# A change to a kernel

A Trainium2 kernel in Tile for eight cores. Each change is traced through the code before it is run; then its result is given, and at the end why.

## The inputs

From the reference program:

~~~python
kernel_name = 'mk_early_fusion_d1_tok_img768_r4_2cabc1'
~~~

The reference program's inputs, by name, type and shape, before any split over the cores:

~~~text
x: bfloat16 [8, 3, 96, 96]
txt: bfloat16 [8, 512, 192]
L0_tok_W: bfloat16 [192, 768]
L0_tok_b: bfloat16 [192]
L0_attn_Wq: bfloat16 [192, 192]
L0_attn_Wk: bfloat16 [192, 192]
L0_attn_Wv: bfloat16 [192, 192]
L0_attn_Wo: bfloat16 [192, 192]
L0_attn_gammas: bfloat16 [3]
L0_attn_gn_weight: bfloat16 [192]
L0_attn_gn_bias: bfloat16 [192]
L0_ffn_router_w: bfloat16 [16, 192]
L0_ffn_w1: bfloat16 [192, 3072]
L0_ffn_w2: bfloat16 [3072, 192]
~~~

## The kernel

This version passes the check below.

~~~python
import numpy as np
import ml_dtypes
from concourse import bass, mybir
from concourse.libnrt import get_dma_mask_from_physical, logical_to_physical_core_id, PhysicalAddress
BF = mybir.dt.bfloat16
F32 = mybir.dt.float32
AF = mybir.ActivationFunctionType
OP = mybir.AluOpType
AX = mybir.AxisListType
L = 548
NB = 5
D = 192
NW = 24
NP = 36
EPS = 1e-5
CA = 384
PS = bass.MemoryType.PSUM
def input_shard_spec():
    ax = ("core_a", "core_b", "hbm")
    return {"x": (ax, None, None, None), "txt": (ax, None, None)}
def _expert(w):
    return w if w < 8 else 8 + (w - 8) // 2
def kernel(tc, ins, outs):
    nc = tc.nc
    V, S, G, T, SP = nc.vector, nc.scalar, nc.gpsimd, nc.tensor, nc.sync
    out = outs[0]
    x = ins["x"]
    with (
        tc.tile_pool(name="const", bufs=1) as cp,
        tc.tile_pool(name="sb", bufs=3) as sb,
        tc.tile_pool(name="sbT", bufs=8) as sbT,
        tc.tile_pool(name="psS", bufs=3, space=PS) as psS,
        tc.tile_pool(name="psT", bufs=2, space=PS) as psT,
        tc.tile_pool(name="psO", bufs=1, space=PS) as psO,
        tc.tile_pool(name="psY", bufs=1, space=PS) as psY,
        tc.tile_pool(name="psX", bufs=1, space=PS) as psX,
    ):
        def bank(pool, dt=F32):
            return pool.tile([128, 512 if dt == F32 else 1024], dt, name="bank")
        ntmp = [0]
        def tmp(dt=F32):
            ntmp[0] += 1
            return bank((psO, psY)[ntmp[0] % 2], dt)
        def order(inst, prev):
            tc.add_manual_dep(inst.ins, prev.ins.name,
                              mybir.DependencyInfo(mybir.DependencyClass.NoSync, mybir.DependencyReason.DATA),
                              reason="order")
        ident = cp.tile([128, 128], BF, name="ident")
        h = cp.tile([128, NB, D], BF, name="h")
        wqk = cp.tile([128, 3, D], BF, name="wqk")
        wst = cp.tile([96, 2, 2, D], BF, name="wst")
        wtok = cp.tile([96, 2, 768], BF, name="wtok")
        patch = cp.tile([128, 768], BF, name="patch")
        patchT = cp.tile([128, 6, 128], BF, name="patchT")
        bb = cp.tile([NP, D], BF, name="bb")
        gam = cp.tile([128, 3], BF, name="gam")
        gnp = cp.tile([96, 2, 2], BF, name="gnp")
        rw = cp.tile([16, D], BF, name="rw")
        w1 = cp.tile([96, 2, 3072], BF, name="w1")
        w2 = cp.tile([128, NW, D], BF, name="w2")
        dist = cp.tile([128, L], F32, name="dist")
        dec = cp.tile([128, 3, L], F32, name="dec")
        sel = cp.tile([96, 2, 2, 96], BF, name="sel")
        vmask = cp.tile([128, 4, 128], BF, name="vmask")
        vone = cp.tile([128, 3 * 65], F32, name="vone")
        hd = lambda t: (96 * t + np.arange(96)) // 64
        sel_np = np.zeros((96, 2, 2, 96), np.float32)
        for t in range(2):
            for u in range(2):
                sel_np[:, t, u, :] = hd(t)[:, None] == hd(u)[None, :]
        vm_np = np.zeros((128, 4, 128), np.float32)
        for b in range(4):
            for i in range(5):
                if b < i:
                    vm_np[:, b, 36 + i] = 1.0
        vo_np = np.zeros((128, 3, 65), np.float32)
        vo_np[0:36, :, 64] = 1.0
        sel_d = nc.inline_tensor(sel_np.reshape(96, -1).astype(ml_dtypes.bfloat16), name="sel_c")
        vm_d = nc.inline_tensor(vm_np.reshape(128, -1).astype(ml_dtypes.bfloat16), name="vm_c")
        vo_d = nc.inline_tensor(vo_np.reshape(128, -1), name="vo_c")
        def wload(eng, k, name):
            eng.dma_start(out=wst[:, k, :, :], in_=ins[name][:, :].rearrange("(z p) d -> p z d", p=96))
        def xload(eng, i, c):
            eng.dma_start(out=patch[6 * i:6 * i + 6, 256 * c:256 * c + 256].rearrange("j (r q) -> j r q", r=16),
                          in_=x[0, c, 16 * i:16 * i + 16, :].rearrange("r (j q) -> j r q", q=16))
        S.preload_act_table_set("natural_log_exp_and_others")
        SP.dma_start(out=h[:, 0:4, :], in_=ins["txt"][0, :, :].rearrange("(p s) d -> p s d", s=4))
        SP.dma_start(out=wqk[:, 0, :], in_=ins["L0_attn_Wq"][0:128, :])
        SP.dma_start(out=wqk[:, 1, :], in_=ins["L0_attn_Wk"][0:128, :])
        SP.dma_start(out=wqk[0:64, 2, :], in_=ins["L0_attn_Wq"][128:192, :])
        SP.dma_start(out=wqk[64:128, 2, :], in_=ins["L0_attn_Wk"][128:192, :])
        wload(SP, 0, "L0_attn_Wv")
        S.dma_start(out=wtok[:], in_=ins["L0_tok_W"][:, :].rearrange("(z p) d -> p z d", p=96))
        G.memset(ident[:], 1.0)
        G.affine_select(out=ident[:], in_=ident[:], pattern=[[-1, 128]], compare_op=OP.is_equal,
                        fill=0.0, base=0, channel_multiplier=1)
        G.dma_start(out=gam[:], in_=ins["L0_attn_gammas"][:].partition_broadcast(128))
        G.iota(dist[:], pattern=[[1, L]], base=0, channel_multiplier=-1, allow_small_or_imprecise_dtypes=True)
        V.memset(patch[:], 0.0)
        V.memset(h[:, 4, :], 0.0)
        for n, (i, c) in enumerate([(i, c) for i in range(6) for c in range(3)]):
            xload(G if n % 5 in (1, 3) else SP, i, c)
        SP.dma_start(out=vmask[:].rearrange("p b c -> p (b c)"), in_=vm_d[:, :])
        SP.dma_start(out=bb[:], in_=ins["L0_tok_b"][:].partition_broadcast(NP))
        SP.dma_start(out=vone[:], in_=vo_d[:, :])
        wload(SP, 1, "L0_attn_Wo")
        SP.dma_start(out=rw[:], in_=ins["L0_ffn_router_w"][:, :])
        SP.dma_start(out=gnp[:, 0, :], in_=ins["L0_attn_gn_weight"][:].rearrange("(t p) -> p t", p=96))
        SP.dma_start(out=gnp[:, 1, :], in_=ins["L0_attn_gn_bias"][:].rearrange("(t p) -> p t", p=96))
        SP.dma_start(out=sel[:].rearrange("p a b c -> p (a b c)"), in_=sel_d[:, :])
        SP.dma_start(out=w1[:], in_=ins["L0_ffn_w1"][:, :].rearrange("(t p) w -> p t w", p=96))
        SP.dma_start(out=w2[:, 0:8, :], in_=ins["L0_ffn_w2"][0:1024, :].rearrange("(b p) d -> p b d", p=128))
        SP.dma_start(out=w2[:, 8:24, :].rearrange("p (b s) d -> p b s d", s=2),
                     in_=ins["L0_ffn_w2"][1024:3072, :].rearrange("(b p s) d -> p b s d", p=128, s=2))
        wT = cp.tile([96, 2, 576], BF, name="wT")
        woT = cp.tile([96, 2, D], BF, name="woT")
        rwT = cp.tile([96, 2, 16], BF, name="rwT")
        wtokT = cp.tile([128, 6, D], BF, name="wtokT")
        xn = cp.tile([128, NB, D], BF, name="xn")
        xnT = cp.tile([96, 2, 640], BF, name="xnT")
        qp = [cp.tile([128, 640], BF, name=f"qp{k}") for k in range(3)]
        kA = cp.tile([128, L], BF, name="kA")
        kB = cp.tile([128, L], BF, name="kB")
        va = cp.tile([128, NB, 3, 65], BF, name="va")
        wvp = cp.tile([96, 2, 3, 65], BF, name="wvp")
        lng = cp.tile([128, 3], F32, name="lng")
        epsb = cp.tile([128, 1], F32, name="epsb")
        onesm = cp.tile([128, 2], BF, name="onesm")
        oT = cp.tile([97, 2, 640], BF, name="oT")
        V.memset(epsb[:], EPS)
        V.memset(qp[0][64:128, :], 0.0)
        V.memset(qp[1][0:64, :], 0.0)
        V.memset(qp[2][0:64, :], 0.0)
        V.memset(qp[0][0:64, L:640], 0.0)
        V.memset(qp[1][64:128, L:640], 0.0)
        V.memset(qp[2][64:128, L:640], 0.0)
        V.memset(xnT[:, :, L:640], 0.0)
        G.memset(va[:, 0:4, :, 64:65], 1.0)
        G.memset(patchT[:], 0.0)
        G.memset(wvp[:, :, :, 64:65], 0.0)
        G.memset(onesm[:], 1.0)
        G.memset(onesm[:, 1:2], 0.0)
        G.memset(onesm[0:NP, 1:2], 1.0)
        wd = [L - 128 * i for i in range(NB)]
        sd = [cp.tile([128, 3, wd[i] + 5], F32, name=f"sd{i}") for i in range(NB)]
        pw = [128 * (4 - i) + 128 for i in range(NB)]
        P = [cp.tile([128, 3, pw[i]], BF, name=f"P{i}") for i in range(NB)]
        for i in (3, 2, 1, 0, 4):
            G.memset(sd[i][:, :, wd[i]:wd[i] + 5], -1e30)
            if i:
                G.memset(sd[i][:, :, wd[i] + i:wd[i] + i + 1], 0.0)
            G.memset(P[i][:, :, wd[i] + 5:pw[i]], 0.0)
        st = cp.tile([128, NB, 6], F32, name="st")
        mv = cp.tile([128, NB, 2], F32, name="mv")
        rs = cp.tile([128, NB], F32, name="rs")
        def ln_stats(src, blocks, st, mv, rs):
            for b in blocks:
                V.bn_stats(out=st[:, b, :], in_=src(b))
                V.bn_aggr(out=mv[:, b, :], in_=st[:, b, :])
            b0, b1 = blocks[0], blocks[-1] + 1
            S.activation(out=rs[:, b0:b1], in_=mv[:, b0:b1, 1], func=AF.Ln, bias=epsb[:, 0:1])
            return S.activation(out=rs[:, b0:b1], in_=rs[:, b0:b1], func=AF.Exp, scale=-0.5)
        def ln_apply(eng, src, dst, b, mv, rs):
            return eng.tensor_scalar(out=dst[:, b, :], in0=src(b), scalar1=mv[:, b, 0:1], scalar2=rs[:, b:b + 1],
                              op0=OP.subtract, op1=OP.mult)
        hb = lambda b: h[:, b, :]
        rexp = ln_stats(hb, [0, 1, 2, 3], st, mv, rs)
        for t in range(2):
            pt = bank(psS, BF)
            for k in range(3):
                T.transpose(out=pt[0:96, 128 * k:128 * k + 128], in_=wqk[:, k, 96 * t:96 * t + 96], identity=ident[:])
            S.copy(out=wT[:, t, 0:384], in_=pt[0:96, 0:384])
        pt = tmp(BF)
        for t in range(2):
            for z in range(2):
                T.transpose(out=pt[0:96, 192 * t + 96 * z:192 * t + 96 * z + 96], in_=wst[:, 0, z, 96 * t:96 * t + 96],
                            identity=ident[0:96, 0:96])
        wvev = S.copy(out=wT[:, :, 384:576], in_=pt[0:96, 0:384].rearrange("d (t c) -> d t c", t=2))
        for b in range(4):
            lapply = ln_apply(V, hb, xn, b, mv, rs)
        for t in range(2):
            pt = bank(psT, BF)
            for b in range(4):
                xtr = T.transpose(out=pt[0:96, 128 * b:128 * b + 128], in_=xn[:, b, 96 * t:96 * t + 96], identity=ident[:])
            last_x = (V.tensor_copy if t else S.copy)(out=xnT[:, t, NP:L].rearrange("d (p s) -> d s p", s=4),
                                                      in_=pt[0:96, 0:512].rearrange("d (s p) -> d s p", s=4))
            if t == 0:
                xev = last_x
        for z in range(2):
            pt = tmp(BF)
            for k in range(3):
                for t in range(2):
                    order(T.transpose(out=pt[:, 192 * k + 96 * t:192 * k + 96 * t + 96],
                                      in_=wtok[:, t, 128 * (3 * z + k):128 * (3 * z + k) + 128],
                                      identity=ident[0:96, 0:96]), xtr)
            order(V.tensor_copy(out=wtokT[:, 3 * z:3 * z + 3, :], in_=pt[:, 0:576].rearrange("p (k d) -> p k d", k=3)), last_x)
        order(V.tensor_scalar(out=lng[:], in0=gam[:], scalar1=1e-18, scalar2=None, op0=OP.max), lapply)
        order(S.activation(out=lng[:], in_=lng[:], func=AF.Ln), wvev)
        for hh in range(3):
            order(S.activation(out=dec[:, hh, :], in_=dist[:], func=AF.Exp, scale=lng[:, hh:hh + 1]), xev)
        G.affine_select(out=dec[:, :, 0:128], in_=dec[:, :, 0:128], pattern=[[0, 3], [1, 128]], compare_op=OP.is_ge,
                        fill=0.0, base=0, channel_multiplier=-1)
        def qk(c0, c1):
            n = c1 - c0
            for g in range(3):
                pq = bank(psS) if n > 64 else tmp()
                for t in range(2):
                    T.matmul(out=pq[:, 0:n], lhsT=wT[:, t, 128 * g:128 * g + 128], rhs=xnT[:, t, c0:c1], start=t == 0, stop=t == 1)
                if g == 0:
                    V.tensor_scalar(out=qp[0][0:64, c0:c1], in0=pq[0:64, 0:n], scalar1=0.125, scalar2=None, op0=OP.mult)
                    V.tensor_scalar(out=qp[1][64:128, c0:c1], in0=pq[64:128, 0:n], scalar1=0.125, scalar2=None, op0=OP.mult)
                elif g == 1:
                    S.copy(out=kA[:, c0:c1], in_=pq[:, 0:n])
                else:
                    S.copy(out=kB[:, c0:c1], in_=pq[:, 0:n])
                    S.mul(out=qp[2][64:128, c0:c1], in_=pq[0:64, 0:n], mul=0.125)
        def vblk(b):
            pv = tmp()
            for t in range(2):
                T.matmul(out=pv[:, 0:D], lhsT=xnT[:, t, 128 * b:128 * b + 128], rhs=wT[:, t, 384:576], start=t == 0, stop=t == 1)
            (V.tensor_copy if b % 2 else S.copy)(out=va[:, b, :, 0:64], in_=pv[:, 0:D].rearrange("p (h e) -> p h e", h=3))
        qk(NP, L)
        for b in (3, 2, 1):
            vblk(b)
        for t in range(2):
            G.tensor_copy(out=wvp[:, t, :, 0:64], in_=wT[:, t, 384:576].rearrange("p (h e) -> p h e", h=3))
        G.memset(oT[96:97, 1, :], 1.0)
        px = bank(psX)
        pt = bank(psT, BF)
        for k in range(6):
            T.transpose(out=pt[:, 128 * k:128 * k + 128], in_=patch[:, 128 * k:128 * k + 128], identity=ident[:])
        V.tensor_copy(out=patchT[:, :, 0:NP], in_=pt[:, 0:768].rearrange("p (k c) -> p k c", k=6)[:, :, 0:NP])
        pe = tmp()
        for k in range(6):
            T.matmul(out=pe[:, 0:D], lhsT=patchT[:, k, :], rhs=wtokT[:, k, :], start=k == 0, stop=k == 5)
        V.tensor_tensor(out=h[0:NP, 4, :], in0=pe[0:NP, 0:D], in1=bb[:], op=OP.add)
        ln_stats(hb, [4], st, mv, rs)
        ln_apply(V, hb, xn, 4, mv, rs)
        pt = tmp(BF)
        for t in range(2):
            T.transpose(out=pt[0:96, 128 * t:128 * t + 128], in_=xn[:, 4, 96 * t:96 * t + 96], identity=ident[:])
        S.copy(out=xnT[:, :, 0:NP], in_=pt[0:96, 0:256].rearrange("d (t c) -> d t c", t=2)[:, :, 0:NP])
        vblk(0)
        pv = tmp()
        for b in range(4):
            T.matmul(out=pv[:, 0:195], lhsT=vmask[:, b, :], rhs=va[:, b, :, :].rearrange("p h e -> p (h e)"),
                     start=b == 0, stop=False)
        for t in range(2):
            T.matmul(out=pv[:, 0:195], lhsT=xnT[:, t, 512:640], rhs=wvp[:, t, :, :].rearrange("p h e -> p (h e)"),
                     start=False, stop=t == 1)
        V.tensor_tensor(out=va[:, 4, :, :].rearrange("p h e -> p (h e)"), in0=pv[:, 0:195], in1=vone[:], op=OP.add)
        qk(0, NP)
        pt = tmp(BF)
        for t in range(2):
            for z in range(2):
                T.transpose(out=pt[0:96, 192 * t + 96 * z:192 * t + 96 * z + 96],
                            in_=wst[:, 1, z, 96 * t:96 * t + 96], identity=ident[0:96, 0:96])
        S.copy(out=woT[:], in_=pt[0:96, 0:384].rearrange("d (t c) -> d t c", t=2))
        pt = tmp(BF)
        for t in range(2):
            T.transpose(out=pt[0:96, 16 * t:16 * t + 16], in_=rw[:, 96 * t:96 * t + 96], identity=ident[0:16, 0:16])
        S.copy(out=rwT[:], in_=pt[0:96, 0:32].rearrange("d (t c) -> d t c", t=2))
        units = [(i, hh) for i in (3, 2, 1, 0, 4) for hh in range(3)]
        nms, pTs, pos = {}, {}, {}
        def stage_a(i, hh):
            w = wd[i]
            c0 = 128 * i
            if hh == 0:
                nms[i] = cp.tile([128, 4], F32, name=f"nm{i}")
            nm = nms[i]
            kk = kB if hh == 2 else kA
            parts = [(0, w)] if w <= 512 else [(0, 274), (274, w)]
            init = 0.0 if i else -3.0e38
            for z, (a0, a1) in enumerate(parts):
                sp_ = bank(psS)
                T.matmul(out=sp_[:, 0:a1 - a0], lhsT=qp[hh][:, c0:c0 + 128], rhs=kk[:, c0 + a0:c0 + a1], start=True, stop=True)
                k = hh if z == len(parts) - 1 else 3
                V.tensor_tensor_reduce(out=sd[i][:, hh, a0:a1], in0=sp_[:, 0:a1 - a0], in1=dec[:, hh, a0:a1], scale=1.0,
                                       scalar=init, op0=OP.mult, op1=OP.max, accum_out=nm[:, k:k + 1])
                init = nm[:, 3:4]
            V.tensor_scalar(out=nm[:, hh:hh + 1], in0=nm[:, hh:hh + 1], scalar1=-1.0, scalar2=None, op0=OP.mult)
            S.activation(out=P[i][:, hh, 0:w + 5], in_=sd[i][:, hh, :], func=AF.Exp, bias=nm[:, hh:hh + 1])
        def stage_b(i, hh):
            nj = NB - i
            pt = bank(psT, BF)
            for j in range(nj):
                T.transpose(out=pt[:, 128 * j:128 * j + 128], in_=P[i][:, hh, 128 * j:128 * j + 128], identity=ident[:])
            pT = sbT.tile([128, 640], BF, name="pT")
            (V.tensor_copy if hh == 1 else S.copy)(out=pT[:, 0:128 * nj], in_=pt[:, 0:128 * nj])
            pTs[i, hh] = pT
        def stage_c(i, hh):
            nj = NB - i
            if hh == 0:
                pos[i] = bank(psO)[:, 0:195].rearrange("p (h e) -> p h e", h=3)
            pov, pT = pos[i], pTs[i, hh]
            for j in range(nj):
                T.matmul(out=pov[:, hh, :], lhsT=pT[:, 128 * j:128 * j + 128], rhs=va[:, i + j, hh, :], start=j == 0, stop=j == nj - 1)
            if hh < 2:
                return
            c0 = 128 * i
            rc = sb.tile([128, 3], F32, name="rc")
            V.reciprocal(out=rc[:], in_=pov[:, :, 64])
            ob = sb.tile([128, D], BF, name="ob")
            V.tensor_tensor(out=ob[:].rearrange("p (h e) -> p h e", h=3), in0=pov[:, :, 0:64],
                            in1=rc[:].unsqueeze(2).broadcast_to([128, 3, 64]), op=OP.mult)
            oq = sb.tile([128, D], BF, name="oq")
            G.tensor_tensor(out=oq[:], in0=ob[:], in1=ob[:], op=OP.mult)
            ot = bank(psY, BF)[0:96, 0:256]
            for t in range(2):
                T.transpose(out=ot[:, 128 * t:128 * t + 128], in_=ob[:, 96 * t:96 * t + 96], identity=ident[:])
            S.copy(out=oT[0:96, :, c0:c0 + 128], in_=ot.rearrange("d (t c) -> d t c", t=2))
            mc = 1 if i == 4 else 0
            for k, src in enumerate((ob, oq)):
                for t in range(2):
                    T.matmul(out=px[0:96, 2 * t + k:2 * t + k + 1], lhsT=src[:, 96 * t:96 * t + 96], rhs=onesm[:, mc:mc + 1],
                             start=(i, k, t) == (units[0][0], 0, 0), stop=i == units[-1][0], skip_group_check=True)
        LOOK = 6
        for u in units[:LOOK]:
            stage_a(*u)
        for n, u in enumerate(units):
            if n + LOOK < len(units):
                stage_a(*units[n + LOOK])
            stage_b(*u)
            if n:
                stage_c(*units[n - 1])
        stage_c(*units[-1])
        xn2 = cp.tile([128, NB, D], BF, name="xn2")
        xn2T = cp.tile([96, 2, 640], BF, name="xn2T")
        gsum = cp.tile([96, 2, 2], BF, name="gsum")
        m2 = cp.tile([96, 2], F32, name="m2")
        ga = cp.tile([96, 2], F32, name="ga")
        gv = cp.tile([96, 2], F32, name="gv")
        gc = cp.tile([96, 2], BF, name="gc")
        woS = cp.tile([97, 2, D], BF, name="woS")
        st2 = cp.tile([128, NB, 6], F32, name="st2")
        mv2 = cp.tile([128, NB, 2], F32, name="mv2")
        rs2 = cp.tile([128, NB], F32, name="rs2")
        nmr = cp.tile([128, NB], F32, name="nmr")
        acb = [bank(psS) for _ in range(3)]
        place = {0: (0, 0), 1: (0, 1), 2: (1, 0), 3: (2, 0), 4: (2, 1)}
        acc = {b: acb[k][:, 256 * u:256 * u + D] for b, (k, u) in place.items()}
        for b in range(NB):
            T.matmul(out=acc[b], lhsT=ident[:], rhs=h[:, b, :], start=place[b][1] == 0, stop=False, skip_group_check=True)
        V.tensor_copy(out=gsum[:].rearrange("p t k -> p (t k)"), in_=px[0:96, 0:4])
        pgv = px[0:96, 32:36].rearrange("p (u k) -> p u k", u=2)
        for u in range(2):
            for t in range(2):
                T.matmul(out=pgv[:, u, :], lhsT=sel[:, t, u, :], rhs=gsum[:, t, :], start=t == 0, stop=t == 1)
        RN = 1.0 / (64.0 * L)
        S.activation(out=m2[:], in_=pgv[:, :, 0], func=AF.Square, scale=RN)
        V.scalar_tensor_tensor(out=gv[:], in0=pgv[:, :, 1], scalar=RN, in1=m2[:], op0=OP.mult, op1=OP.subtract)
        V.tensor_scalar(out=gv[:], in0=gv[:], scalar1=0.0, scalar2=EPS, op0=OP.max, op1=OP.add)
        S.activation(out=gv[:], in_=gv[:], func=AF.Ln)
        S.activation(out=gv[:], in_=gv[:], func=AF.Exp, scale=-0.5)
        V.tensor_tensor(out=ga[:], in0=gv[:], in1=gnp[:, 0, :], op=OP.mult)
        V.scalar_tensor_tensor(out=m2[:], in0=pgv[:, :, 0], scalar=RN, in1=ga[:], op0=OP.mult, op1=OP.mult)
        V.tensor_tensor(out=gc[:], in0=gnp[:, 1, :], in1=m2[:], op=OP.subtract)
        V.tensor_scalar(out=woS[0:96, 0, :], in0=woT[:, 0, :], scalar1=ga[:, 0:1], scalar2=None, op0=OP.mult)
        S.mul(out=woS[0:96, 1, :], in_=woT[:, 1, :], mul=ga[:, 1:2])
        pr = px[:, 320:512]
        for t in range(2):
            T.matmul(out=pr, lhsT=gc[:, t:t + 1].broadcast_to([96, 128]), rhs=woT[:, t, :], start=t == 0, stop=t == 1)
        S.copy(out=woS[96:97, 1, :], in_=pr[96:97, :])
        def ocol(t, b):
            r = oT[0:96 + t, t, :]
            return r[:, 0:128] if b == 4 else r[:, NP:L].rearrange("d (p s) -> d s p", s=4)[:, b, :]
        def wo_ln(blocks, after):
            b0, nb1 = blocks[0], blocks[-1] + 1
            for t in range(2):
                for b in blocks:
                    m = T.matmul(out=acc[b], lhsT=ocol(t, b), rhs=woS[0:96 + t, t, :], start=False, stop=t == 1, skip_group_check=True)
                    if after:
                        order(m, after[0])
            for b in blocks:
                i = V.bn_stats(out=st2[:, b, :], in_=acc[b])
                if after:
                    order(i, after[1])
            for b in blocks:
                agg = V.bn_aggr(out=mv2[:, b, :], in_=st2[:, b, :])
            S.activation(out=rs2[:, b0:nb1], in_=mv2[:, b0:nb1, 1], func=AF.Ln, bias=epsb[:, 0:1])
            e = S.activation(out=rs2[:, b0:nb1], in_=rs2[:, b0:nb1], func=AF.Exp, scale=-0.5)
            return m, agg, e
        def norm_t(blocks, act):
            b0, nb1 = blocks[0], blocks[-1] + 1
            for b in blocks:
                if b in act:
                    V.scalar_tensor_tensor(out=nmr[:, b:b + 1], in0=mv2[:, b, 0:1], scalar=-1.0, in1=rs2[:, b:b + 1], op0=OP.mult, op1=OP.mult)
            for b in blocks:
                if b in act:
                    S.activation(out=xn2[:, b, :], in_=acc[b], func=AF.Identity, bias=nmr[:, b:b + 1], scale=rs2[:, b:b + 1])
                else:
                    ln_apply(V, lambda b: acc[b], xn2, b, mv2, rs2)
                pt = bank(psT, BF)
                for t in range(2):
                    T.transpose(out=pt[0:96, 128 * t:128 * t + 128], in_=xn2[:, b, 96 * t:96 * t + 96], identity=ident[:])
                (V.tensor_copy if b == 1 else S.copy)(out=xn2T[:, :, 128 * b:128 * b + 128],
                                                      in_=pt[0:96, 0:256].rearrange("d (t c) -> d t c", t=2))
        def router(blocks, comb, cscr, ps):
            nb = len(blocks)
            b0 = blocks[0]
            lgb = bank(ps)
            lg = lgb[:, 0:16 * nb].rearrange("p (b e) -> p b e", b=nb)
            for k, b in enumerate(blocks):
                for t in range(2):
                    T.matmul(out=lg[:, k, :], lhsT=xn2T[:, t, 128 * b:128 * b + 128], rhs=rwT[:, t, :], start=t == 0, stop=t == 1)
            m8 = cp.tile([128, nb, 8], F32, name=f"m8{b0}")
            th = cp.tile([128, nb, 16], F32, name=f"th{b0}")
            dn = cp.tile([128, nb, 16], F32, name=f"dn{b0}")
            mr = cp.tile([128, nb, 16], F32, name=f"mr{b0}")
            cb = cp.tile([128, 128], BF, name=f"cb{b0}")
            sm = cp.tile([128, nb], F32, name=f"sm{b0}")
            G.memset(cb[:], 0.0)
            for k in range(nb):
                V.max(out=m8[:, k, :], in_=lg[:, k, :])
            V.tensor_tensor(out=th[:], in0=lg, in1=m8[:, :, 0:1].broadcast_to([128, nb, 16]), op=OP.subtract)
            order(S.activation(out=th[:], in_=th[:], func=AF.Tanh, scale=0.5), gtab)
            for k in range(nb):
                V.match_replace(out=mr[:, k, :], in_to_replace=m8[:, k, :], in_values=lg[:, k, :], imm_value=-3.0e38)
            V.tensor_tensor(out=mr[:], in0=mr[:], in1=lg, op=OP.is_lt)
            V.tensor_scalar(out=dn[:], in0=th[:], scalar1=-1.0, scalar2=1.0, op0=OP.mult, op1=OP.add)
            V.reciprocal(out=dn[:], in_=dn[:])
            V.scalar_tensor_tensor(out=mr[:], in0=th[:], scalar=1.0, in1=mr[:], op0=OP.add, op1=OP.mult)
            V.tensor_tensor(out=mr[:], in0=mr[:], in1=dn[:], op=OP.mult)
            V.reduce_sum(out=sm[:], in_=mr[:], axis=AX.X)
            V.reciprocal(out=sm[:], in_=sm[:])
            V.tensor_tensor(out=cb[:, 0:16 * nb].rearrange("p (b e) -> p b e", b=nb), in0=mr[:],
                            in1=sm[:].unsqueeze(2).broadcast_to([128, nb, 16]), op=OP.mult)
            pc = bank(ps, BF)
            T.transpose(out=pc[:, 0:128], in_=cb[:], identity=ident[:])
            cT = cp.tile([48, 128], BF, name=f"cT{b0}")
            V.tensor_copy(out=cT[0:16 * nb, :], in_=pc[0:16 * nb, 0:128])
            for k in range(nb):
                (SP, S)[k % 2].dma_start(out=cscr[:, 128 * k:128 * k + 128], in_=cT[16 * k:16 * k + 16, :])
            for z in range(2):
                SP.dma_start(out=comb[:, 8 * z:8 * z + 8, :], in_=cscr[8 * z:8 * z + 8, :].partition_broadcast(128))
        combA = cp.tile([128, 16, CA], BF, name="combA")
        combB = cp.tile([128, 16, 256], BF, name="combB")
        A, B = [0, 1, 2], [3, 4]
        ia = wo_ln(A, None)
        ib = wo_ln(B, ia)
        gtab = S.preload_act_table_set("gelu_apprx_tanh_and_others")
        order(gtab, ib[2])
        norm_t(A, (2,))
        norm_t(B, (4,))
        router(A, combA, nc.dram_tensor("cscrA", [16, CA], BF), psO)
        router(B, combB, nc.dram_tensor("cscrB", [16, 256], BF), psY)
        osb = cp.tile([128, NB, D], BF, name="osb")
        hT = [cp.tile([128, 640], BF, name=f"hT{w}") for w in range(NW)]
        for w in range(NW):
            G.memset(hT[w][:, L:640], 0.0)
        phpool = (psT, psX, psT, psO, psY)
        nph = [0]
        def up(w, c0, c1, comb):
            n = c1 - c0
            ph = bank(phpool[nph[0] % 5])
            nph[0] += 1
            if w < 8:
                lt = lambda t: w1[:, t, 128 * w:128 * w + 128]
            else:
                e, s = (w - 8) // 2, (w - 8) % 2
                lt = lambda t: w1[:, t, 1024 + 256 * e:1280 + 256 * e].rearrange("p (q s) -> p q s", s=2)[:, :, s]
            for t in range(2):
                T.matmul(out=ph[:, 0:n], lhsT=lt(t), rhs=xn2T[:, t, c0:c1], start=t == 0, stop=t == 1)
            gi = S.activation(out=hT[w][:, c0:c1], in_=ph[:, 0:n], func=AF.Gelu_apprx_tanh)
            if c0 == 0:
                order(gi, gtab)
            V.tensor_tensor(out=hT[w][:, c0:c1], in0=hT[w][:, c0:c1], in1=comb[:, _expert(w), 0:n], op=OP.mult)
        def down(w, blocks):
            for b in blocks:
                T.matmul(out=acc[b], lhsT=hT[w][:, 128 * b:128 * b + 128], rhs=w2[:, w, :],
                         start=False, stop=w == NW - 1, skip_group_check=True)
        for w in range(NW):
            up(w, 0, CA, combA)
        for w in range(NW):
            up(w, CA, L, combB)
            down(w, (0, 1))
        V.tensor_copy(out=osb[:, 0:2, :], in_=acb[0][:].rearrange("p (u c) -> p u c", u=2)[:, :, 0:D])
        for b in (2, 3, 4):
            for w in range(NW):
                down(w, (b,))
            (S.copy if b == 2 else V.tensor_copy)(out=osb[:, b, :], in_=acc[b])
        pieces = [(0, 2), (2, 3), (3, 4), (4, 5)]
        ev = [cp.tile([128, 8, (b1 - b0) * D], BF, name=f"ev{b0}") for b0, b1 in pieces]
        txto = out[:, NP:L, :].rearrange("r (p s) d -> p r s d", s=4)
        pato = out[:, 0:NP, :].rearrange("r p d -> p r d")
        with tc.collective(replica_groups=[list(range(8))], shared_outs=[e[:] for e in ev], sems=len(pieces)) as cc:
            for arm in tc.SwitchCoreId([mybir.EngineType.Pool, mybir.EngineType.SP], n=128):
                rank = arm.logical % 8
                phys = [logical_to_physical_core_id(arm.logical - rank + r, arm.node_id_4) for r in range(8)]
                if rank:
                    pa = PhysicalAddress.from_phys(phys[0], node_id=arm.node_id_4)
                    mask = get_dma_mask_from_physical(phys[rank], phys[0])
                    for k, (b0, b1) in enumerate(pieces):
                        n = NP if b0 == 4 else 128
                        cc.remote_dma(ev[k][0:n, rank, :], osb[0:n, b0:b1, :].rearrange("p s d -> p (s d)"),
                                      remote_sem=cc.sems[k], pid=pa.pnc, routing_id=pa.rid, dma_engine_mask=mask)
                else:
                    cc.wait_entry_barrier(synchronizes=[e[:] for e in ev])
                    tot = sum(bin(get_dma_mask_from_physical(phys[r], phys[0])).count("1") for r in range(1, 8))
                    for k, (b0, b1) in enumerate(pieces):
                        if b0 < 4:
                            own, dst = txto[:, 0, b0:b1, :], txto[:, 1:8, b0:b1, :]
                            src, osrc = ev[k][:, 1:8, :].rearrange("p r (s d) -> p r s d", d=D), osb[:, b0:b1, :]
                        else:
                            own, dst, src, osrc = pato[:, 0, :], pato[:, 1:8, :], ev[k][0:NP, 1:8, :], osb[0:NP, 4, :]
                        SP.dma_start(out=own, in_=osrc)
                        cc.wait_inc(cc.sems[k], tot, acquire=[ev[k][:]])
                        SP.dma_start(out=dst, in_=src)
~~~

## The check

Each version is built for the chip and then run in the instruction-level simulator with its race detector on. The run must end, and the outputs must be finite and agree with the reference within bounds. A version can fail by a data race, a semaphore race, a deadlock, NaN or inf, wrong values, a read of memory that it has not written, or a refusal by the build. The simulator fills memory that was never written with NaN and refuses most reads of bytes that still belong to an earlier tile. Tile gives a tile its slot at its first write; tiles of one tag take their slots in the order in which the code first writes them, while other ready work may be reordered; a deadlock over slots is found when the kernel is built. The race detector takes semaphore waits and drains, with what follows from them, as order. Queue order serves between TensorE's matmuls and transposes, except in the row-tile case below; on another engine it does not order a compute instruction's write after an earlier compute instruction's read, whatever the distance. It also counts as data races, when nothing orders them, two engines on one PSUM bank and 32-partition quadrant, reads included; two matmuls from different row tiles of one tiling mode into one bank and quadrant; and two Pool instructions in which different Q7 cores both read or both write the same 16 partitions, the cores being counted from each operand's start partition. A wait on an engine's compute instruction covers its earlier compute instructions. Most reads of SBUF or PSUM bytes last written under another tensor's name are refused, padding included.

## Change 1, to the kernel above

~~~diff
--- before.py
+++ after.py
@@ -1,3 +1,4 @@
+import dataclasses
 import numpy as np
 import ml_dtypes
 from concourse import bass, mybir
@@ -56,7 +57,7 @@
         gam = cp.tile([128, 3], BF, name="gam")
         gnp = cp.tile([96, 2, 2], BF, name="gnp")
         rw = cp.tile([16, D], BF, name="rw")
-        w1 = cp.tile([96, 2, 3072], BF, name="w1")
+        w1 = cp.tile([128, 2, 3072], BF, name="w1")
         w2 = cp.tile([128, NW, D], BF, name="w2")
         dist = cp.tile([128, L], F32, name="dist")
         dec = cp.tile([128, 3, L], F32, name="dec")
@@ -108,13 +109,14 @@
         SP.dma_start(out=gnp[:, 0, :], in_=ins["L0_attn_gn_weight"][:].rearrange("(t p) -> p t", p=96))
         SP.dma_start(out=gnp[:, 1, :], in_=ins["L0_attn_gn_bias"][:].rearrange("(t p) -> p t", p=96))
         SP.dma_start(out=sel[:].rearrange("p a b c -> p (a b c)"), in_=sel_d[:, :])
-        SP.dma_start(out=w1[:], in_=ins["L0_ffn_w1"][:, :].rearrange("(t p) w -> p t w", p=96))
+        SP.dma_start(out=w1[:, 0, :], in_=ins["L0_ffn_w1"][0:128, :])
+        SP.dma_start(out=w1[:, 1, :], in_=ins["L0_ffn_w1"][64:192, :])
         SP.dma_start(out=w2[:, 0:8, :], in_=ins["L0_ffn_w2"][0:1024, :].rearrange("(b p) d -> p b d", p=128))
         SP.dma_start(out=w2[:, 8:24, :].rearrange("p (b s) d -> p b s d", s=2),
                      in_=ins["L0_ffn_w2"][1024:3072, :].rearrange("(b p s) d -> p b s d", p=128, s=2))
         wT = cp.tile([96, 2, 576], BF, name="wT")
         woT = cp.tile([96, 2, D], BF, name="woT")
-        rwT = cp.tile([96, 2, 16], BF, name="rwT")
+        rwT = cp.tile([128, 2, 16], BF, name="rwT")
         wtokT = cp.tile([128, 6, D], BF, name="wtokT")
         xn = cp.tile([128, NB, D], BF, name="xn")
         xnT = cp.tile([96, 2, 640], BF, name="xnT")
@@ -138,6 +140,7 @@
         G.memset(va[:, 0:4, :, 64:65], 1.0)
         G.memset(patchT[:], 0.0)
         G.memset(wvp[:, :, :, 64:65], 0.0)
+        G.memset(rwT[0:64, 1, :], 0.0)
         G.memset(onesm[:], 1.0)
         G.memset(onesm[:, 1:2], 0.0)
         G.memset(onesm[0:NP, 1:2], 1.0)
@@ -258,8 +261,9 @@
         S.copy(out=woT[:], in_=pt[0:96, 0:384].rearrange("d (t c) -> d t c", t=2))
         pt = tmp(BF)
         for t in range(2):
-            T.transpose(out=pt[0:96, 16 * t:16 * t + 16], in_=rw[:, 96 * t:96 * t + 96], identity=ident[0:16, 0:16])
-        S.copy(out=rwT[:], in_=pt[0:96, 0:32].rearrange("d (t c) -> d t c", t=2))
+            T.transpose(out=pt[:, 16 * t:16 * t + 16], in_=rw[:, 64 * t:64 * t + 128], identity=ident[0:16, 0:16])
+        S.copy(out=rwT[:, 0, :], in_=pt[:, 0:16])
+        S.copy(out=rwT[64:128, 1, :], in_=pt[64:128, 16:32])
         units = [(i, hh) for i in (3, 2, 1, 0, 4) for hh in range(3)]
         nms, pTs, pos = {}, {}, {}
         def stage_a(i, hh):
@@ -324,8 +328,10 @@
             if n:
                 stage_c(*units[n - 1])
         stage_c(*units[-1])
-        xn2 = cp.tile([128, NB, D], BF, name="xn2")
-        xn2T = cp.tile([96, 2, 640], BF, name="xn2T")
+        xn2 = cp.tile([128, NB, 2, 128], BF, name="xn2")
+        xn2T = cp.tile([128, 2, 512], BF, name="xn2T")
+        xn2P = cp.tile([128, 2, 128], BF, name="xn2P")
+        h2p = cp.tile([NP, D], F32, name="h2p")
         gsum = cp.tile([96, 2, 2], BF, name="gsum")
         m2 = cp.tile([96, 2], F32, name="m2")
         ga = cp.tile([96, 2], F32, name="ga")
@@ -336,11 +342,14 @@
         mv2 = cp.tile([128, NB, 2], F32, name="mv2")
         rs2 = cp.tile([128, NB], F32, name="rs2")
         nmr = cp.tile([128, NB], F32, name="nmr")
-        acb = [bank(psS) for _ in range(3)]
-        place = {0: (0, 0), 1: (0, 1), 2: (1, 0), 3: (2, 0), 4: (2, 1)}
-        acc = {b: acb[k][:, 256 * u:256 * u + D] for b, (k, u) in place.items()}
-        for b in range(NB):
-            T.matmul(out=acc[b], lhsT=ident[:], rhs=h[:, b, :], start=place[b][1] == 0, stop=False, skip_group_check=True)
+        fT = cp.tile([96, 2, 128], BF, name="fT")
+        G.memset(xn2[:, 4, :, :], 0.0)
+        G.memset(fT[:], 0.0)
+        acb = [bank(psT) for _ in range(2)]
+        acc = [acb[b // 2][:, 256 * (b % 2):256 * (b % 2) + D] for b in range(4)]
+        acc4 = px[:, 64:64 + D]
+        for b in range(4):
+            T.matmul(out=acc[b], lhsT=ident[:], rhs=h[:, b, :], start=b % 2 == 0, stop=False, skip_group_check=True)
         V.tensor_copy(out=gsum[:].rearrange("p t k -> p (t k)"), in_=px[0:96, 0:4])
         pgv = px[0:96, 32:36].rearrange("p (u k) -> p u k", u=2)
         for u in range(2):
@@ -354,131 +363,198 @@
         S.activation(out=gv[:], in_=gv[:], func=AF.Exp, scale=-0.5)
         V.tensor_tensor(out=ga[:], in0=gv[:], in1=gnp[:, 0, :], op=OP.mult)
         V.scalar_tensor_tensor(out=m2[:], in0=pgv[:, :, 0], scalar=RN, in1=ga[:], op0=OP.mult, op1=OP.mult)
-        V.tensor_tensor(out=gc[:], in0=gnp[:, 1, :], in1=m2[:], op=OP.subtract)
-        V.tensor_scalar(out=woS[0:96, 0, :], in0=woT[:, 0, :], scalar1=ga[:, 0:1], scalar2=None, op0=OP.mult)
+        igc = V.tensor_tensor(out=gc[:], in0=gnp[:, 1, :], in1=m2[:], op=OP.subtract)
+        order(V.tensor_scalar(out=woS[0:96, 0, :], in0=woT[:, 0, :], scalar1=ga[:, 0:1], scalar2=None, op0=OP.mult), igc)
         S.mul(out=woS[0:96, 1, :], in_=woT[:, 1, :], mul=ga[:, 1:2])
         pr = px[:, 320:512]
         for t in range(2):
-            T.matmul(out=pr, lhsT=gc[:, t:t + 1].broadcast_to([96, 128]), rhs=woT[:, t, :], start=t == 0, stop=t == 1)
+            ipr = T.matmul(out=pr, lhsT=gc[:, t:t + 1].broadcast_to([96, 128]), rhs=woT[:, t, :], start=t == 0, stop=t == 1)
         S.copy(out=woS[96:97, 1, :], in_=pr[96:97, :])
-        def ocol(t, b):
-            r = oT[0:96 + t, t, :]
-            return r[:, 0:128] if b == 4 else r[:, NP:L].rearrange("d (p s) -> d s p", s=4)[:, b, :]
-        def wo_ln(blocks, after):
-            b0, nb1 = blocks[0], blocks[-1] + 1
+        pe_prev = [None]
+        def pch(inst):
+            if pe_prev[0] is not None:
+                order(inst, pe_prev[0])
+            pe_prev[0] = inst
+            return inst
+        pch(ipr)
+        for t in range(2):
+            for b in range(4):
+                pch(T.matmul(out=acc[b], lhsT=oT[0:96 + t, t, NP:L].rearrange("d (p s) -> d s p", s=4)[:, b, :],
+                             rhs=woS[0:96 + t, t, :], start=False, stop=t == 1, skip_group_check=True))
+        for t in range(2):
+            pch(T.matmul(out=acc4, lhsT=oT[0:96 + t, t, 0:128], rhs=woS[0:96 + t, t, :], start=t == 0, stop=t == 1,
+                         skip_group_check=True))
+        def rstd(b0, b1):
+            S.activation(out=rs2[:, b0:b1], in_=mv2[:, b0:b1, 1], func=AF.Ln, bias=epsb[:, 0:1])
+            return S.activation(out=rs2[:, b0:b1], in_=rs2[:, b0:b1], func=AF.Exp, scale=-0.5)
+        for b in range(4):
+            i = V.bn_stats(out=st2[:, b, :], in_=acc[b])
+            order(i, igc)
+        for b in range(4):
+            agg = V.bn_aggr(out=mv2[:, b, :], in_=st2[:, b, :])
+        rstd(0, 4)
+        order(V.tensor_tensor(out=h2p[:], in0=acc4[0:NP, :], in1=h[0:NP, 4, :], op=OP.add), agg)
+        V.bn_stats(out=st2[0:NP, 4, :], in_=h2p[:])
+        agg4 = V.bn_aggr(out=mv2[0:NP, 4, :], in_=st2[0:NP, 4, :])
+        S.activation(out=rs2[0:NP, 4:5], in_=mv2[0:NP, 4:5, 1], func=AF.Ln, bias=epsb[0:NP, 0:1])
+        ex4 = S.activation(out=rs2[0:NP, 4:5], in_=rs2[0:NP, 4:5], func=AF.Exp, scale=-0.5)
+        V.scalar_tensor_tensor(out=nmr[:, 2:4], in0=mv2[:, 2:4, 0], scalar=-1.0, in1=rs2[:, 2:4], op0=OP.mult, op1=OP.mult)
+        def win(ap, n=128):
+            v = ap[:, 0:128].unsqueeze(1).broadcast_to([n, 2, 128])
+            lst = [list(x) for x in v.ap]
+            lst[-2] = [64, 2]
+            return dataclasses.replace(v, ap=lst)
+        for b in range(4):
+            if b < 2:
+                V.tensor_scalar(out=xn2[:, b, :, :], in0=win(acc[b]), scalar1=mv2[:, b, 0:1], scalar2=rs2[:, b:b + 1],
+                                op0=OP.subtract, op1=OP.mult)
+            else:
+                S.activation(out=xn2[:, b, :, :], in_=win(acc[b]), func=AF.Identity, bias=nmr[:, b:b + 1], scale=rs2[:, b:b + 1])
+        for b in range(4):
+            pt = bank(psS, BF)
             for t in range(2):
-                for b in blocks:
-                    m = T.matmul(out=acc[b], lhsT=ocol(t, b), rhs=woS[0:96 + t, t, :], start=False, stop=t == 1, skip_group_check=True)
-                    if after:
-                        order(m, after[0])
-            for b in blocks:
-                i = V.bn_stats(out=st2[:, b, :], in_=acc[b])
-                if after:
-                    order(i, after[1])
-            for b in blocks:
-                agg = V.bn_aggr(out=mv2[:, b, :], in_=st2[:, b, :])
-            S.activation(out=rs2[:, b0:nb1], in_=mv2[:, b0:nb1, 1], func=AF.Ln, bias=epsb[:, 0:1])
-            e = S.activation(out=rs2[:, b0:nb1], in_=rs2[:, b0:nb1], func=AF.Exp, scale=-0.5)
-            return m, agg, e
-        def norm_t(blocks, act):
-            b0, nb1 = blocks[0], blocks[-1] + 1
-            for b in blocks:
-                if b in act:
-                    V.scalar_tensor_tensor(out=nmr[:, b:b + 1], in0=mv2[:, b, 0:1], scalar=-1.0, in1=rs2[:, b:b + 1], op0=OP.mult, op1=OP.mult)
-            for b in blocks:
-                if b in act:
-                    S.activation(out=xn2[:, b, :], in_=acc[b], func=AF.Identity, bias=nmr[:, b:b + 1], scale=rs2[:, b:b + 1])
-                else:
-                    ln_apply(V, lambda b: acc[b], xn2, b, mv2, rs2)
-                pt = bank(psT, BF)
+                pch(T.transpose(out=pt[:, 128 * t:128 * t + 128], in_=xn2[:, b, t, :], identity=ident[:]))
+            xev = (S.copy if b < 2 else V.tensor_copy)(out=xn2T[:, :, 128 * b:128 * b + 128],
+                                                      in_=pt[:, 0:256].rearrange("d (t c) -> d t c", t=2))
+        cscrA = nc.dram_tensor("cscrA", [16 * 4, 128], BF)
+        cscrB = nc.dram_tensor("cscrB", [16, NP], BF)
+        combA = cp.tile([128, 16, 512], BF, name="combA")
+        combB = cp.tile([128, 16, NP], BF, name="combB")
+        def router(lhs, nb, early):
+            lgb = bank(psO)
+            lg = lgb[:, 0:16 * nb].rearrange("p (b e) -> p b e", b=nb)
+            for k in range(nb):
                 for t in range(2):
-                    T.transpose(out=pt[0:96, 128 * t:128 * t + 128], in_=xn2[:, b, 96 * t:96 * t + 96], identity=ident[:])
-                (V.tensor_copy if b == 1 else S.copy)(out=xn2T[:, :, 128 * b:128 * b + 128],
-                                                      in_=pt[0:96, 0:256].rearrange("d (t c) -> d t c", t=2))
-        def router(blocks, comb, cscr, ps):
-            nb = len(blocks)
-            b0 = blocks[0]
-            lgb = bank(ps)
-            lg = lgb[:, 0:16 * nb].rearrange("p (b e) -> p b e", b=nb)
-            for k, b in enumerate(blocks):
-                for t in range(2):
-                    T.matmul(out=lg[:, k, :], lhsT=xn2T[:, t, 128 * b:128 * b + 128], rhs=rwT[:, t, :], start=t == 0, stop=t == 1)
-            m8 = cp.tile([128, nb, 8], F32, name=f"m8{b0}")
-            th = cp.tile([128, nb, 16], F32, name=f"th{b0}")
-            dn = cp.tile([128, nb, 16], F32, name=f"dn{b0}")
-            mr = cp.tile([128, nb, 16], F32, name=f"mr{b0}")
-            cb = cp.tile([128, 128], BF, name=f"cb{b0}")
-            sm = cp.tile([128, nb], F32, name=f"sm{b0}")
+                    pch(T.matmul(out=lg[:, k, :], lhsT=lhs(t, k), rhs=rwT[:, t, :], start=t == 0, stop=t == 1))
+            yield
+            m8 = cp.tile([128, nb, 8], F32, name=f"m8{nb}")
+            th = cp.tile([128, nb, 16], F32, name=f"th{nb}")
+            dn = cp.tile([128, nb, 16], F32, name=f"dn{nb}")
+            mr = cp.tile([128, nb, 16], F32, name=f"mr{nb}")
+            cb = cp.tile([128, 128], BF, name=f"cb{nb}")
+            sm = cp.tile([128, nb], F32, name=f"sm{nb}")
             G.memset(cb[:], 0.0)
             for k in range(nb):
                 V.max(out=m8[:, k, :], in_=lg[:, k, :])
             V.tensor_tensor(out=th[:], in0=lg, in1=m8[:, :, 0:1].broadcast_to([128, nb, 16]), op=OP.subtract)
-            order(S.activation(out=th[:], in_=th[:], func=AF.Tanh, scale=0.5), gtab)
+            if early:
+                ex = S.activation(out=th[:], in_=th[:], func=AF.Exp)
+                order(gtab(), ex)
+            else:
+                order(S.activation(out=th[:], in_=th[:], func=AF.Tanh, scale=0.5), gtab())
             for k in range(nb):
                 V.match_replace(out=mr[:, k, :], in_to_replace=m8[:, k, :], in_values=lg[:, k, :], imm_value=-3.0e38)
             V.tensor_tensor(out=mr[:], in0=mr[:], in1=lg, op=OP.is_lt)
-            V.tensor_scalar(out=dn[:], in0=th[:], scalar1=-1.0, scalar2=1.0, op0=OP.mult, op1=OP.add)
-            V.reciprocal(out=dn[:], in_=dn[:])
-            V.scalar_tensor_tensor(out=mr[:], in0=th[:], scalar=1.0, in1=mr[:], op0=OP.add, op1=OP.mult)
-            V.tensor_tensor(out=mr[:], in0=mr[:], in1=dn[:], op=OP.mult)
-            V.reduce_sum(out=sm[:], in_=mr[:], axis=AX.X)
+            if not early:
+                V.tensor_scalar(out=dn[:], in0=th[:], scalar1=-1.0, scalar2=1.0, op0=OP.mult, op1=OP.add)
+                V.reciprocal(out=dn[:], in_=dn[:])
+                V.scalar_tensor_tensor(out=mr[:], in0=th[:], scalar=1.0, in1=mr[:], op0=OP.add, op1=OP.mult)
+                th = dn
+            for k in range(nb):
+                V.tensor_tensor_reduce(out=mr[:, k, :], in0=mr[:, k, :], in1=th[:, k, :], scale=1.0, scalar=0.0,
+                                       op0=OP.mult, op1=OP.add, accum_out=sm[:, k:k + 1])
             V.reciprocal(out=sm[:], in_=sm[:])
-            V.tensor_tensor(out=cb[:, 0:16 * nb].rearrange("p (b e) -> p b e", b=nb), in0=mr[:],
+            V.tensor_tensor(out=cb[:, 0:16 * nb].rearrange("p (e b) -> p b e", b=nb), in0=mr[:],
                             in1=sm[:].unsqueeze(2).broadcast_to([128, nb, 16]), op=OP.mult)
-            pc = bank(ps, BF)
-            T.transpose(out=pc[:, 0:128], in_=cb[:], identity=ident[:])
-            cT = cp.tile([48, 128], BF, name=f"cT{b0}")
-            V.tensor_copy(out=cT[0:16 * nb, :], in_=pc[0:16 * nb, 0:128])
-            for k in range(nb):
-                (SP, S)[k % 2].dma_start(out=cscr[:, 128 * k:128 * k + 128], in_=cT[16 * k:16 * k + 16, :])
-            for z in range(2):
-                SP.dma_start(out=comb[:, 8 * z:8 * z + 8, :], in_=cscr[8 * z:8 * z + 8, :].partition_broadcast(128))
-        combA = cp.tile([128, 16, CA], BF, name="combA")
-        combB = cp.tile([128, 16, 256], BF, name="combB")
-        A, B = [0, 1, 2], [3, 4]
-        ia = wo_ln(A, None)
-        ib = wo_ln(B, ia)
-        gtab = S.preload_act_table_set("gelu_apprx_tanh_and_others")
-        order(gtab, ib[2])
-        norm_t(A, (2,))
-        norm_t(B, (4,))
-        router(A, combA, nc.dram_tensor("cscrA", [16, CA], BF), psO)
-        router(B, combB, nc.dram_tensor("cscrB", [16, 256], BF), psY)
+            pc = lgb[:, 256:384]
+            pch(T.matmul(out=pc, lhsT=cb[:], rhs=ident[:], start=True, stop=True))
+            cT = cp.tile([64, 128], BF, name=f"cT{nb}")
+            V.tensor_copy(out=cT[0:16 * nb, :], in_=pc[0:16 * nb, :])
+            yield cT
+        gt = []
+        def gtab():
+            if not gt:
+                gt.append(S.preload_act_table_set("gelu_apprx_tanh_and_others"))
+                order(gt[0], ex4)
+            return gt[0]
+        rA = router(lambda t, k: xn2T[:, t, 128 * k:128 * k + 128], 4, True)
+        next(rA)
+        order(V.tensor_scalar(out=xn2[0:NP, 4, :, :], in0=win(h2p[:], NP), scalar1=mv2[0:NP, 4, 0:1], scalar2=rs2[0:NP, 4:5],
+                              op0=OP.subtract, op1=OP.mult), xev)
         osb = cp.tile([128, NB, D], BF, name="osb")
-        hT = [cp.tile([128, 640], BF, name=f"hT{w}") for w in range(NW)]
+        hT = [cp.tile([128, 512], BF, name=f"hT{w}") for w in range(NW)]
+        hP = [cp.tile([128, 12, NP], BF, name=f"hP{k}") for k in range(2)]
+        seq5 = [psS, psS, psS, psY, psX]
+        nph = [0]
+        def w1c(w, t):
+            if w < 8:
+                return lambda r0, r1: w1[r0:r1, t, 128 * w:128 * w + 128]
+            e, s = (w - 8) // 2, (w - 8) % 2
+            return lambda r0, r1: w1[r0:r1, t, 1024 + 256 * e:1280 + 256 * e].rearrange("p (q s) -> p q s", s=2)[:, :, s]
+        def wide(w, out, rhs, start):
+            t = w % 2
+            pch(T.matmul(out=out, lhsT=w1c(w, t)(0, 128), rhs=rhs[:, t, :], start=start, stop=False, skip_group_check=True))
+        def half(w, out, rhs):
+            t = 1 - w % 2
+            r0 = 64 * t
+            pch(T.matmul(out=out, lhsT=w1c(w, t)(r0, r0 + 64), rhs=rhs[r0:r0 + 64, t, :], start=False, stop=True,
+                         skip_group_check=True))
+        def up(g, banks):
+            ws = range(4 * g, 4 * g + 4)
+            ph = {}
+            for w in ws:
+                ph[w] = bank(banks[nph[0] % len(banks)])
+                nph[0] += 1
+                wide(w, ph[w][:], xn2T, True)
+            for w in ws:
+                half(w, ph[w][:], xn2T)
+            for w in ws:
+                order(S.activation(out=hT[w][:], in_=ph[w][:], func=AF.Gelu_apprx_tanh), gtab())
+                V.tensor_tensor(out=hT[w][:], in0=hT[w][:], in1=combA[:, _expert(w), :], op=OP.mult)
+        def down(ws, blocks):
+            for w in ws:
+                for b in blocks:
+                    pch(T.matmul(out=acc[b], lhsT=hT[w][:, 128 * b:128 * b + 128], rhs=w2[:, w, :],
+                                 start=False, stop=w == NW - 1, skip_group_check=True))
+        up(0, seq5)
+        (cTA,) = rA
+        SP.dma_start(out=cscrA[:, :], in_=cTA[:])
+        for z in range(8):
+            SP.dma_start(out=combA[:, 2 * z:2 * z + 2, :].rearrange("p e c -> p (e c)"),
+                         in_=cscrA[8 * z:8 * z + 8, :].rearrange("r c -> (r c)").partition_broadcast(128))
+        up(1, seq5)
+        pt = bank(psO, BF)
+        for t in range(2):
+            pch(T.transpose(out=pt[:, 128 * t:128 * t + 128], in_=xn2[:, 4, t, :], identity=ident[:]))
+        V.tensor_copy(out=xn2P[:], in_=pt[:, 0:256].rearrange("d (t c) -> d t c", t=2))
+        up(2, seq5)
+        rP = router(lambda t, k: xn2P[:, t, :], 1, False)
+        next(rP)
+        up(3, seq5)
+        (cTP,) = rP
+        SP.dma_start(out=cscrB[:, :], in_=cTP[0:16, 0:NP])
+        SP.dma_start(out=combB[:].rearrange("p e c -> p (e c)"), in_=cscrB[:, :].rearrange("e c -> (e c)").partition_broadcast(128))
+        down(range(0, 4), (0, 1))
+        up(4, seq5)
+        down(range(4, 10), (0, 1))
+        up(5, seq5)
+        down(range(10, 14), (0, 1))
+        php = [bank(psO), bank(psX)]
         for w in range(NW):
-            G.memset(hT[w][:, L:640], 0.0)
-        phpool = (psT, psX, psT, psO, psY)
-        nph = [0]
-        def up(w, c0, c1, comb):
-            n = c1 - c0
-            ph = bank(phpool[nph[0] % 5])
-            nph[0] += 1
-            if w < 8:
-                lt = lambda t: w1[:, t, 128 * w:128 * w + 128]
-            else:
-                e, s = (w - 8) // 2, (w - 8) % 2
-                lt = lambda t: w1[:, t, 1024 + 256 * e:1280 + 256 * e].rearrange("p (q s) -> p q s", s=2)[:, :, s]
-            for t in range(2):
-                T.matmul(out=ph[:, 0:n], lhsT=lt(t), rhs=xn2T[:, t, c0:c1], start=t == 0, stop=t == 1)
-            gi = S.activation(out=hT[w][:, c0:c1], in_=ph[:, 0:n], func=AF.Gelu_apprx_tanh)
-            if c0 == 0:
-                order(gi, gtab)
-            V.tensor_tensor(out=hT[w][:, c0:c1], in0=hT[w][:, c0:c1], in1=comb[:, _expert(w), 0:n], op=OP.mult)
-        def down(w, blocks):
-            for b in blocks:
-                T.matmul(out=acc[b], lhsT=hT[w][:, 128 * b:128 * b + 128], rhs=w2[:, w, :],
-                         start=False, stop=w == NW - 1, skip_group_check=True)
+            wide(w, php[w % 2][:, NP * (w // 2):NP * (w // 2) + NP], xn2P[:, :, 0:NP], w < 2)
         for w in range(NW):
-            up(w, 0, CA, combA)
+            half(w, php[w % 2][:, NP * (w // 2):NP * (w // 2) + NP], xn2P[:, :, 0:NP])
+        for k in range(2):
+            S.activation(out=hP[k][:].rearrange("p w c -> p (w c)"), in_=php[k][:, 0:12 * NP], func=AF.Gelu_apprx_tanh)
+            V.tensor_tensor(out=hP[k][:, 0:4, :], in0=hP[k][:, 0:4, :],
+                            in1=combB[:, 0:8, :].rearrange("p (e k) c -> p e k c", k=2)[:, :, k, :], op=OP.mult)
+            V.tensor_tensor(out=hP[k][:, 4:12, :], in0=hP[k][:, 4:12, :], in1=combB[:, 8:16, :], op=OP.mult)
+        down(range(14, 24), (0, 1))
+        V.tensor_copy(out=osb[:, 0:2, :], in_=acb[0][:].rearrange("p (u c) -> p u c", u=2)[:, :, 0:D])
+        for b in (2, 3):
+            down(range(NW), (b,))
+            (S.copy if b == 2 else V.tensor_copy)(out=osb[:, b, :], in_=acc[b])
+        pf = bank(psY)
         for w in range(NW):
-            up(w, CA, L, combB)
-            down(w, (0, 1))
-        V.tensor_copy(out=osb[:, 0:2, :], in_=acb[0][:].rearrange("p (u c) -> p u c", u=2)[:, :, 0:D])
-        for b in (2, 3, 4):
-            for w in range(NW):
-                down(w, (b,))
-            (S.copy if b == 2 else V.tensor_copy)(out=osb[:, b, :], in_=acc[b])
+            for c in range(2):
+                pch(T.matmul(out=pf[0:96, NP * c:NP * c + NP], lhsT=w2[:, w, 96 * c:96 * c + 96], rhs=hP[w % 2][:, w // 2, :],
+                             start=w == 0 and c == 0, stop=w == NW - 1, skip_group_check=True))
+        S.copy(out=fT[:, :, 0:NP], in_=pf[0:96, 0:2 * NP].rearrange("p (c k) -> p c k", c=2))
+        po = bank(psS)
+        for c in range(2):
+            pch(T.matmul(out=po[:, 96 * c:96 * c + 96], lhsT=fT[:, c, :], rhs=ident[0:96, 0:96], start=c == 0, stop=True,
+                         skip_group_check=True))
+        V.tensor_tensor(out=osb[0:NP, 4, :], in0=po[0:NP, 0:D], in1=h2p[:], op=OP.add)
         pieces = [(0, 2), (2, 3), (3, 4), (4, 5)]
         ev = [cp.tile([128, 8, (b1 - b0) * D], BF, name=f"ev{b0}") for b0, b1 in pieces]
         txto = out[:, NP:L, :].rearrange("r (p s) d -> p r s d", s=4)
~~~

### Trace

1. The hunks, in order.
- `import dataclasses`; `w1` becomes `[128, 2, 3072]`, loaded by two DMAs of rows 0:128 and 64:192.
- `rwT` becomes 128 partitions; a Pool memset of `rwT[0:64, 1, :]`, two transposes of 128 columns, two copies.
- `xn2` becomes `[128, NB, 2, 128]`, `xn2T` `[128, 2, 512]`; new `xn2P`, `h2p`, `fT`.
- `acb` moves from three psS banks to two psT banks; block 4 accumulates in `px[:, 64:256]`.
- A TensorE chain `pch` is added; `wo_ln`, `norm_t` and the old router go; windows `win` and a generator `router` come in.
- `up` works in groups of four with `wide`/`half` matmuls; `combA` is 512 wide; patches go through `php`, `hP`, `pf`, `po`.

2. Weight windows. `w1[:, 0]` holds rows 0..127, `w1[:, 1]` rows 64..191. For w=0, `wide` takes t=0 (rows 0..127) and `half` takes t=1, r0=64, which is rows 128..191: 192 rows once each. For w=1, `wide` takes 64..191 and `half` takes t=0, r0=0, rows 0..63. For w=23 the odd case repeats. `rwT[64:128, 1]` gets columns 128..191 of `rw`, and `rwT[0:64, 1]` is zeroed, so the router also counts each row once.

3. Do the 64-row matmuls collide as row tiles? In `up` each w owns a whole bank, so it gets one `half` only. In the patch part, `php[w % 2]` receives r0 = 64 for even w and r0 = 0 for odd w; bank 0 sees only row tile 64 and bank 1 only row tile 0. The mapping `php[w % 2]` closes it; wide matmuls are of another tiling mode.

4. Banks. The pools are 3+2+1+1+1 = 8. After `acb` takes both psT slots, no later `bank(psT)` occurs. psS serves transposes, then `up`, then `po`; psO serves the `rA` logits, the `xn2P` transposes, the `rP` logits and `php[0]`, each previous user being read before the next is first written. `pc` lies in `lgb[:, 256:384]`, columns 1024..1535 bytes, in the same bank but after the logits groups have stopped.

5. Flags in `px`. `acc4` starts with `start=t == 0` after `ipr` in the chain, clearing bits over the bank; `pr` and `pgv` are finished groups whose data stay. The `acc[b]` matmuls at t=1 need `woS[96:97, 1, :]`, written by the copy that reads `pr`, so that read is finished before `acc4` writes. This closes.

6. Window operand. `win` gives steps `[64, 2]`, `[1, 128]`, reaching column 64+127 = 191 inside D=192. Partition step is untouched. Only reads use it, so the overlap is harmless.

7. Comb layout. `cb` is written as `(e b)`, so `cT` row 4e+b; `cscrA` flattened is e, then 512 tokens. Trip z=0 loads experts 0,1 from rows 0..7; z=7 loads 14,15 from rows 56..63. The values are right once loaded.

8. When is `combA` loaded relative to its readers? The code order is `next(rA)`, then `up(0, seq5)`, then `(cTA,) = rA`, then the DMAs into `combA`. `next(rA)` runs the generator only to its first `yield`, after the logits matmuls. `up` is a plain function with no `yield`, so `up(0, seq5)` traces at once, for w = 0..3, `V.tensor_tensor(out=hT[w][:], in0=hT[w][:], in1=combA[:, _expert(w), :], op=OP.mult)`. Experts 0..3 are read, 4 × 512 columns on 128 partitions.

9. Does any earlier line write `combA`? It is created by `cp.tile([128, 16, 512], BF, name="combA")`. No memset or copy names it. Its only writer is the loop `for z in range(8): SP.dma_start(out=combA[:, 2 * z:2 * z + 2, :]...` placed after `up(0, seq5)`. Tile tracks dependencies from the access history, in the order of the code, so for w=0..3 the history holds no write; the later DMA becomes a write after these reads and is made to wait for them. Reordering cannot put the load first.

10. Groups g=1..5 come after the load; trip g=1 (w=4..7) reads experts 4..7 properly. The patch side reads `combB` after its DMA. So exactly w=0..3 multiply by bytes never written under that name. The tile has not even had a first write, the point at which a slot is given.

11. Table ordering. The first `gtab()` call is in `up(0)`, so the preload is created before the router's Exp is traced, and `order(gtab(), ex)` later makes the earlier-traced preload follow `ex`. Is that a cycle? `ex` needs `th`, from the logits, which precede `up(0)` in `pch`; nothing in it needs a gelu. The chain at `pc` follows `up(0)`'s four matmuls, whose banks (three psS, psY) were freed by transposes and `stage_c`. There is no cycle in these edges; how the builder takes an edge onto a later instruction is not shown.

12. Remaining new names. `xn2[:, 4]` is zeroed before partial writing; `fT` is zeroed, then its first 36 columns are filled. `rs2` and `mv2` of block 4 are read only on 0:NP. `hP[k]` maps w=2j+k to slot j, with experts 2j+k or 4+j, matching the two multiplies. SBUF: growth in `xn2`, `xn2T`, `xn2P`, `h2p`, `fT`, `hP` is 640+768+512+768+512+1728 = 4928 bytes; `hT` gives back 6144 and the combs 20480−17536 = 2944, so space falls.

13. Forecast. The read in step 8 is certain on every schedule: four multiplies take `combA` before anything has written it. The likeliest report is a read of never-written memory; NaN spreading from it, or a build refusal over a tile read without a slot, are the alternatives. The forward edge of step 11 is only a possible second fault.

Verdict before the run: it reads memory that it has not written, or goes out of bounds (chance of passing: 4 in 100).

### Result

The version read memory that it had not written, or went out of bounds.

~~~text
concourse.bass_interp.WorkerFailure: Worker process crashed during simulation: 1 (exit code 1), 2 (exit code 1), 3 (exit code 1), 4 (exit code 1), 5 (exit code 1), 6 (exit code 1), 7 (exit code 1), 8 (exit code 1)
Worker 1 raised RuntimeError: Attempt to read data for sbuf tensor combA_781 (id: 104) accessed memory that's uninitialized
(The other workers' errors are in this exception's `raised`, and on stderr.)
~~~

## Trying a fix

Steps 8 and 9 found this fault: worker 1 names `combA_781` as uninitialized, and `up(0, seq5)` traces its four multiplies by `combA` before the loop of eight loads. The repair must trace `(cTA,) = rA` and those loads first; moving the one call does so. `combB` is already loaded before its reads.

~~~diff
--- before.py
+++ after.py
@@ -507,5 +507,4 @@
                     pch(T.matmul(out=acc[b], lhsT=hT[w][:, 128 * b:128 * b + 128], rhs=w2[:, w, :],
                                  start=False, stop=w == NW - 1, skip_group_check=True))
-        up(0, seq5)
         (cTA,) = rA
         SP.dma_start(out=cscrA[:, :], in_=cTA[:])
@@ -513,4 +512,5 @@
             SP.dma_start(out=combA[:, 2 * z:2 * z + 2, :].rearrange("p e c -> p (e c)"),
                          in_=cscrA[8 * z:8 * z + 8, :].rearrange("r c -> (r c)").partition_broadcast(128))
+        up(0, seq5)
         up(1, seq5)
         pt = bank(psO, BF)
~~~

Every multiply by `combA` now follows its loads in the access history, so it waits for them. The first `gtab()` call also moves behind the router's Exp, so the edge onto `ex` points backwards. The `pc` matmul comes before group 0 in the `pch` chain and needs nothing from it. No tile, bank or SBUF byte is added, and each group still takes four distinct banks. The remaining risk is a later fault which the early stop hid. Chance of passing: 86 in 100.

The patched version passed the check.

The pass confirms that loading `combA` before `up(0, seq5)` cures the uninitialized read; no chip run was made. The patch orders more than the fault needs: through `pch`, group 0's `wide` and `half` matmuls now follow the router's `pc`, so their overlap with the router's Vector and Scalar work is given up. Placing only group 0's multiplies after the loads would keep it, but the preload's edge onto a later-traced `ex` (step 11) would then stay too. The rest of the change stays.

## Why change 1 failed

The rule comes from the code and from Tile's dependency tracking by access history: a read traced before any write waits for no write, and the later DMA is ordered after the read instead.

In the kernel before the change the same multiply was safe because both `router(...)` calls, which loaded `combA` and `combB`, ran before the first `up`.

A chip would be harmed: it would multiply the first four hidden blocks by whatever SBUF held, with results carried by `down` into the output (not run).

The trace in hindsight. Steps 8 and 9 decided it, and they hold. Step 12 is false in "768+512+768+512+1728 = 4928 bytes": `xn2T` went from 2 × 640 to 2 × 512 bf16, so it shrinks by 512, and the sum is 3648; the fall in space stands. Step 11 miscounts in "`up(0)`'s four matmuls": `up(0)` puts eight on the chain, four `wide` and four `half`, into the four banks it names. Its open doubt, an edge onto a later-traced `ex`, is settled for the build alone: the failing version was built and reached the simulator, so the builder accepted the edge. The patched version calls `gtab()` first after `ex` is traced, so its pass says nothing of that edge in a full run.

To carry over. When a change turns a producer into a generator or splits it around its consumers, list for each tile the first traced read and the first traced write, including reads hidden inside helper functions called between the two halves.
